# Splitting the broadcast of the sorted edge keys into two transfers, and the waits of the one-hot builder on them

A Trainium2 kernel in raw Bass, reviewed for correctness before it was run.

## The reference

~~~python
import numpy as np
import jax
import jax.numpy as jnp
def _softmax(x, axis=-1):
    return jax.nn.softmax(x, axis=axis)
def _gelu(x):
    return jax.nn.gelu(x, approximate=True)
def _silu(x):
    return jax.nn.silu(x)
def _sigmoid(x):
    return jax.nn.sigmoid(x)
def _layernorm(x, axis=-1, eps=1e-05):
    m = jnp.mean(x, axis=axis, keepdims=True)
    v = jnp.var(x, axis=axis, keepdims=True)
    return (x - m) / jnp.sqrt(v + eps)
def _scatter_add(tgt, idx, src, axis=0):
    return tgt.at[idx].add(src)
def _segment_sum(src, seg, n):
    return jax.ops.segment_sum(src, seg, n)
kernel_name = 'mk_gnn_resnorm_d2_gnn_r64_3adfcb'
def setup_inputs(seed: int=0):
    np.random.seed(seed)
    _w = jnp.asarray
    def _rec_inputs():
        import jax
        import jax.numpy as jnp
        _gk = jax.random.key(seed)
        x = -0.0003929 + 0.9999 * jax.random.normal(jax.random.fold_in(_gk, 1), (256, 1024), jnp.float32)
        src = jax.random.randint(jax.random.fold_in(_gk, 2), (8192,), 0, 256, jnp.int32)
        dst = jax.random.randint(jax.random.fold_in(_gk, 3), (8192,), 0, 256, jnp.int32)
        _o = jnp.argsort(dst, stable=True)
        src = src[_o]
        dst = dst[_o]
        return (x, src, dst)
    x, src, dst = _rec_inputs()
    def _L0_gnn_setup():
        import jax, jax.numpy as jnp
        import numpy as np
        NH, NO = (64, 192)
        N = NH + NO
        E_HH, E_OO, E_HO = (128, 640, 256)
        E = E_HH + E_OO + E_HO
        D = 1024
        key = jax.random.key(seed)
        ks = jax.random.split(key, 12)
        w = lambda k, s: jax.random.normal(k, s, jnp.float32) * 0.02
        return {'n_f': jax.random.normal(ks[0], (N, D), jnp.float32), 'W_hh': w(ks[1], (2 * D, D)), 'b_hh': jnp.zeros((D,), jnp.float32), 'W_oo': w(ks[2], (2 * D, D)), 'b_oo': jnp.zeros((D,), jnp.float32), 'W_ho': w(ks[3], (2 * D, D)), 'b_ho': jnp.zeros((D,), jnp.float32), 'W_a': w(ks[4], (D, 1)), 'b_a': jnp.zeros((1,), jnp.float32), 'W_hn': w(ks[5], (2 * D, D)), 'b_hn': jnp.zeros((D,), jnp.float32), 'W_on': w(ks[6], (2 * D, D)), 'b_on': jnp.zeros((D,), jnp.float32), 'edge_src': jax.random.randint(ks[7], (E,), 0, N, jnp.int32), 'edge_dst': jax.random.randint(ks[8], (E,), 0, N, jnp.int32)}
    _L0_gnn_all = _L0_gnn_setup()
    _L0_gnn_in = {k: v for k, v in _L0_gnn_all.items() if k in ('W_hh', 'b_hh', 'W_oo', 'b_oo', 'W_ho', 'b_ho', 'W_a', 'b_a', 'W_hn', 'b_hn', 'W_on', 'b_on')}
    del _L0_gnn_all
    def _L1_gnn_setup():
        import jax, jax.numpy as jnp
        import numpy as np
        NEG_SLOPE = 0.1
        EPS = 1e-05
        key = jax.random.key(seed)
        k1, k2, k3, k4, k5 = jax.random.split(key, 5)
        N, E, DIN, DOUT = (10000, 2500, 1024, 1024)
        x = jax.random.normal(k1, (N, DIN), dtype=jnp.float32)
        W = jax.random.normal(k2, (DIN, DOUT), dtype=jnp.float32) * 0.02
        a = jax.random.normal(k3, (1, 2 * DOUT), dtype=jnp.float32) * 0.02
        src = jax.random.randint(k4, (E,), 0, N, dtype=jnp.int64)
        dst = jax.random.randint(k5, (E,), 0, N, dtype=jnp.int64)
        return {'x': x, 'W': W, 'a': a, 'src': src, 'dst': dst}
    _L1_gnn_all = _L1_gnn_setup()
    _L1_gnn_in = {k: v for k, v in _L1_gnn_all.items() if k in ('W', 'a')}
    del _L1_gnn_all
    return {'x': x, 'src': src, 'dst': dst, 'L0_gnn_W_hh': _L0_gnn_in['W_hh'], 'L0_gnn_b_hh': _L0_gnn_in['b_hh'], 'L0_gnn_W_oo': _L0_gnn_in['W_oo'], 'L0_gnn_b_oo': _L0_gnn_in['b_oo'], 'L0_gnn_W_ho': _L0_gnn_in['W_ho'], 'L0_gnn_b_ho': _L0_gnn_in['b_ho'], 'L0_gnn_W_a': _L0_gnn_in['W_a'], 'L0_gnn_b_a': _L0_gnn_in['b_a'], 'L0_gnn_W_hn': _L0_gnn_in['W_hn'], 'L0_gnn_b_hn': _L0_gnn_in['b_hn'], 'L0_gnn_W_on': _L0_gnn_in['W_on'], 'L0_gnn_b_on': _L0_gnn_in['b_on'], 'L1_gnn_W': _L1_gnn_in['W'], 'L1_gnn_a': _L1_gnn_in['a']}
def reference(x, src, dst, L0_gnn_W_hh, L0_gnn_b_hh, L0_gnn_W_oo, L0_gnn_b_oo, L0_gnn_W_ho, L0_gnn_b_ho, L0_gnn_W_a, L0_gnn_b_a, L0_gnn_W_hn, L0_gnn_b_hn, L0_gnn_W_on, L0_gnn_b_on, L1_gnn_W, L1_gnn_a):
    import jax
    import jax.numpy as jnp
    def _L0_gnn_ref(n_f, W_hh, b_hh, W_oo, b_oo, W_ho, b_ho, W_a, b_a, W_hn, b_hn, W_on, b_on, edge_src, edge_dst):
        import jax, jax.numpy as jnp
        import numpy as np
        NH, NO = (64, 192)
        N = NH + NO
        E_HH, E_OO, E_HO = (128, 640, 256)
        E = E_HH + E_OO + E_HO
        D = 1024
        feat = jnp.concatenate([n_f[edge_src], n_f[edge_dst]], axis=1)
        e_hh = jax.nn.relu(feat[:E_HH] @ W_hh + b_hh)
        e_oo = jax.nn.relu(feat[E_HH:E_HH + E_OO] @ W_oo + b_oo)
        e_ho = jax.nn.relu(feat[E_HH + E_OO:] @ W_ho + b_ho)
        e_f = jnp.concatenate([e_hh, e_oo, e_ho], axis=0)
        logit = (e_f @ W_a + b_a)[:, 0]
        m = jax.lax.stop_gradient(jax.ops.segment_max(logit, edge_dst, num_segments=N))
        ex = jnp.exp(logit - m[edge_dst])
        den = jax.ops.segment_sum(ex, edge_dst, num_segments=N)
        alpha = ex / den[edge_dst]
        z_f = jax.ops.segment_sum(alpha[:, None] * n_f[edge_src], edge_dst, num_segments=N)
        nf2 = jnp.concatenate([n_f, z_f], axis=1)
        h_new = jax.nn.relu(nf2[:NH] @ W_hn + b_hn)
        o_new = jax.nn.relu(nf2[NH:] @ W_on + b_on)
        return jnp.concatenate([h_new, o_new], axis=0)
    def _L1_gnn_ref(x, W, a, src, dst):
        import jax, jax.numpy as jnp
        import numpy as np
        NEG_SLOPE = 0.1
        EPS = 1e-05
        N = x.shape[0]
        d = W.shape[1]
        h = x @ W
        a_l, a_r = (a[0, :d], a[0, d:])
        al = h @ a_l
        ar = h @ a_r
        e = jnp.exp(-jax.nn.leaky_relu(al[src] + ar[dst], negative_slope=NEG_SLOPE))
        rowsum = jax.ops.segment_sum(e, src, num_segments=N)
        h_prime = jax.ops.segment_sum(e[:, None] * h[dst], src, num_segments=N)
        h_prime = h_prime / (rowsum[:, None] + EPS)
        return jax.nn.elu(h_prime)
    x = _layernorm(x + _L0_gnn_ref(x, L0_gnn_W_hh, L0_gnn_b_hh, L0_gnn_W_oo, L0_gnn_b_oo, L0_gnn_W_ho, L0_gnn_b_ho, L0_gnn_W_a, L0_gnn_b_a, L0_gnn_W_hn, L0_gnn_b_hn, L0_gnn_W_on, L0_gnn_b_on, src, dst), axis=-1)
    x = _layernorm(x + _L1_gnn_ref(x, L1_gnn_W, L1_gnn_a, src, dst), axis=-1)
    return x
_drawn_inputs = setup_inputs
def setup_inputs(seed=0):
    import zlib
    import numpy as np
    out = dict(_drawn_inputs(seed))
    spreads = {'L0_gnn_b_hh': (0.0, 2.0),
     'L0_gnn_b_oo': (0.0, 2.0),
     'L0_gnn_b_ho': (0.0, 0.8),
     'L0_gnn_b_hn': (0.0, 0.1),
     'L0_gnn_b_on': (0.0, 0.1)}
    factors = {'L0_gnn_W_hh': 8.0, 'L0_gnn_W_oo': 8.0, 'L0_gnn_W_ho': 2.998, 'L0_gnn_W_a': 2.766}
    for name, (base, spread) in spreads.items():
        noise = np.random.default_rng([zlib.crc32(name.encode()), seed]).standard_normal(out[name].shape)
        drawn = base * np.exp(spread * noise) if base else spread * noise
        out[name] = jnp.asarray(drawn.astype(out[name].dtype))
    for name, factor in factors.items():
        out[name] = (out[name] * factor).astype(out[name].dtype)
    return out
~~~

## The kernel before

This version passed the check below.

Parts that the change does not touch are left out, as marked.

~~~python
from contextlib import ExitStack
import concourse.bass as bass
from concourse import mybir
P = 128
N = 256
D = 1024
E = 8192
NH = 64
E_HH, E_OO = 128, 640
E_ST = E_HH + E_OO
E_HO = E - E_ST
JH = E_HO // P
JS = JH // 2
JO = E_OO // P
Q = 64
NC = (N // Q) ** 2
U = 4
NT = -(-(JH + NC - 1) // U) * U
TURNS = NT // U
LAG = 6
KC = D // P
NS = 4
NB = 4
SLOPE, EPS_L1, EPS_LN = 0.1, 1e-5, 1e-5
BIG = 3.0e38
# ... lines 26 to 30 left out
ALU = mybir.AluOpType
ACT = mybir.ActivationFunctionType
AX = mybir.AxisListType.X
AXY = mybir.AxisListType.XY
def gnn_two_layers(nc, x, src, dst, W_hh, b_hh, W_oo, b_oo, W_ho, b_ho, W_a, b_a, W_hn, b_hn, W_on, b_on,
                   L1_W, L1_a, out):
    ctx = ExitStack()
    with ctx:
        def sb(name, shape, dt=F32, stack=ctx):
            return stack.enter_context(nc.sbuf_tensor(name, shape, dt))
        def sem(name):
            return ctx.enter_context(nc.semaphore(name))
# ... lines 43 to 115 left out
        sort.close()
        key_rows = sb("key_rows", [P, 2, NT * P], U8, regions)
        x_both = sb("x_both", [P, KC, 2, 2, Q], F32R, regions)
        top_static = sb("top_static", [P, 2, N], F32, regions)
        regions.close()
        last = ExitStack()
        PT = sb("PT", [P, 2, N], F32, last)
        zT_hi = sb("zT_hi", [P, KC, N], F32R, last)
        zT_lo = sb("zT_lo", [P, KC, N], F32R, last)
        z_both = sb("z_both", [P, KC, 2, 2, Q], F32R, last)
        bn_bc = sb("bn_bc", [P, 2, D], F32, last)
        x1 = sb("x1", [P, 2, D], F32, last)
        h1 = sb("h1", [P, 2, D], F32, last)
        y1 = sb("y1", [P, 2, D], F32, last)
        y2 = sb("y2", [P, 2, D], F32, last)
        last.close()
        soft = junk[:, 0, :].bitcast(F32)
        key_dram = nc.dram_tensor("key_rows_scratch", [2, NT, P], U8, kind="Internal").ap()
        ps = ctx.enter_context(nc.psum_tensor("ps", [P, 4096], F32))
        G0, G1 = ps[:, 0:2048], ps[:, 2048:4096]
        def flat(T, a=0, b=KC):
            return T[:, a:b, :].rearrange("p c n -> p (c n)")
        def bank(b):
            return ps[:, b * 512:(b + 1) * 512]
        x_in = sem("x_in")
        edges_in = sem("edges_in")
        hh_rows_in = sem("hh_rows_in")
        st_rows_in = sem("st_rows_in")
        consts_in = sem("consts_in")
        biases_in = sem("biases_in")
        w_in = [sem(f"w_in{i}") for i in range(NS)]
        hi_made = sem("hi_made")
        lo_made = sem("lo_made")
        lo_pool = sem("lo_pool")
        chunk_used = sem("chunk_used")
        pool_done = sem("pool_done")
        dve_done = sem("dve_done")
        setup_done = sem("setup_done")
        pe_step = sem("pe_step")
        act_step = sem("act_step")
        dve_step = sem("dve_step")
        placed = sem("placed")
        keys_out = sem("keys_out")
        keys_back = sem("keys_back")
        st_oh = sem("st_oh")
        st_made = sem("st_made")
        dist_made = sem("dist_made")
        oh_made = sem("oh_made")
        keys_staged = sem("keys_staged")
        gathered = sem("gathered")
        reduced = sem("reduced")
        ones_made = sem("ones_made")
        last_made = sem("last_made")
        sc_made = sem("sc_made")
        quarter_hi = sem("quarter_hi")
        scattered = sem("scattered")
        both_made = sem("both_made")
        out_in = sem("out_in")
        stream = [("hh", W_hh, k) for k in range(0, 2 * KC, 2)]
        stream += [("oo", W_oo, k) for k in range(0, 2 * KC, 2)]
        stream += [("ho", W_ho, k) for k in range(0, 2 * KC, 2)]
        for k in range(0, 2 * KC, 2):
            stream += [("hn", W_hn, k), ("on", W_on, k)]
        stream += [("l1", L1_W, k) for k in range(0, KC, 2)]
        chunks = [(name, k + i) for name, _, k in stream for i in range(2)]
        turn = {key: n for n, key in enumerate(chunks)}
        END = {"hh": 16, "ooA": 24, "ooB": 32, "hoA": 40, "hoB": 48, "updx": 64, "upd": 80, "h1": 88}
        UX = END["hoB"] + 12
        def by_pool(n):
            return NB < n < END["hh"] and n % 3 == 2 or END["ooB"] + NB <= n < UX and n % 2 == 1                 or n >= UX and n % 4 == 3
        def lo_count(n, pool):
            return sum(by_pool(m) == pool for m in range(n + 1))
        PE_STAGES = ["xT", "ghT0", "ghT1", "totals", "perm0", "perm1", "keysT", "hoB_0", "PT", "zT0", "zT1", "q1", "x1T0", "x1T1", "h_0", "albc", "hp0", "hp1"]
        ACT_STAGES = ["xT", "ghT0", "ghT1", "ooA_hi", "ooB_hi0", "ooB_hi1", "soft", "zT0", "both0", "zT1", "both1", "q0_low", "q1_low",
                      "sd0", "x1_0", "sd1", "x1T0", "x1T1", "h1_0", "h1_1", "lrelu", "elu0", "elu1", "sd2", "out0",
                      "sd3"]
        DVE_STAGES = ["tot", "xT", "ghT0", "ghT1", "slots", "tiles0", "steer", "D_hh", "ooA_b", "ooA_lo", "ooB_lo", "key0",
                      "tiles1", "D_oo", "keys", "hoA_b", "hoA_lo", "key_u8",  "hoB_lo", "maxima", "P", "PT", "zT0",
                      "zT1", "var0", "scale0", "var1", "x1_1", "x1T0", "x1T1", "al", "lr", "ET", "neg0", "neg1", "var2", "scale2", "var3",
                      "out1"]
        def pe_at(s):
            return PE_STAGES.index(s) + 1
        def act_at(s):
            return ACT_STAGES.index(s) + 1
        def dve_at(s):
            return DVE_STAGES.index(s) + 1
        block = ctx.enter_context(nc.Block())
        @block.sync
        def _(sp):
            for k, v in enumerate((src, dst)):
                sp.dma_start(st_row[:, k, 0:E_HH], v[0:E_HH].partition_broadcast(P)).then_inc(hh_rows_in, 16)
            sp.dma_start(x_nat[:], x.rearrange("(h p) d -> p h d", p=P)).then_inc(x_in, 16)
            for n, (name, W, k) in enumerate(stream):
                if n >= NS:
                    last_of = 2 * (n - NS) + 1
                    sp.wait_ge(lo_made, lo_count(last_of, False))
                    if lo_count(last_of, True):
                        sp.wait_ge(lo_pool, lo_count(last_of, True))
                sp.dma_start(W_raw[:, n % NS, :, :], W[k * P:(k + 2) * P, :].rearrange("(i p) d -> p i d", p=P)) \
                  .then_inc(w_in[n % NS], 16)
            sp.wait_ge(act_step, act_at("out0"))
            sp.dma_start(out[0:P, :], y2[:, 0, :]).then_inc(out_in, 16)
            sp.wait_ge(dve_step, dve_at("out1"))
            sp.dma_start(out[P:N, :], y2[:, 1, :]).then_inc(out_in, 16)
            sp.wait_ge(out_in, 32)
        @block.gpsimd
        def _(pool):
            mine = [0]
            def link(ins):
                mine[0] += 1
                ins.then_inc(pool_done, 1)
                pool.wait_ge(pool_done, mine[0])
            ga = nc.gpsimd
            exact = dict(allow_small_or_imprecise_dtypes=True)
            ga.memset(gate[:], 1.0).then_inc(pool_done, 1)
            ga.iota(irow[:], pattern=[[1, N + 1]], base=0, channel_multiplier=0, **exact).then_inc(pool_done, 1)
            ga.memset(ident[:], 0.0).then_inc(pool_done, 1)
            for h in range(2):
                ga.iota(pcol[:, 1 + h:2 + h], pattern=[[0, 1]], base=h * P, channel_multiplier=1, **exact) \
                  .then_inc(pool_done, 1)
            ga.memset(tri[:], 1.0).then_inc(pool_done, 1)
            ga.memset(ones_b[:], 1.0).then_inc(pool_done, 1)
            ga.memset(ones_f[:], 1.0).then_inc(pool_done, 1)
            ga.memset(zero_b[:], 0.0).then_inc(pool_done, 1)
            ga.memset(spare[:], 0.0).then_inc(pool_done, 1)
            ga.memset(eps_ln[:], EPS_LN).then_inc(pool_done, 1)
            pool.wait_ge(pool_done, 11)
            mine[0] = 11
            link(ga.affine_select(out=ident[:], in_=ident[:], compare_op=ALU.not_equal, fill=1.0, base=0,
                                  pattern=[[-1, P]], channel_multiplier=1))
            link(ga.affine_select(out=tri[:], in_=tri[:], compare_op=ALU.is_gt, fill=0.0, base=0,
                                  pattern=[[1, P]], channel_multiplier=-1))
            link(ga.memset(gate[:, :, 0:1], 0.0))
            for q in range(2):
                link(ga.iota(pcol[q * Q:(q + 1) * Q, 0:1], pattern=[[0, 1]], base=1, channel_multiplier=1, **exact))
            link(ga.tensor_scalar(pcol[:, 3:4], pcol[:, 0:1], -1.0, None, ALU.mult))
            ga.nop().then_inc(setup_done, 1)
            pool.wait_ge(hh_rows_in, 32)
            for k in range(2):
                for h in range(2):
                    ga.tensor_scalar(st_ohT[:, k, h, :], st_row[:, k, 0:P], pcol[:, 1 + h:2 + h], None,
                                     ALU.is_equal).then_inc(st_oh, 1)
            def oo_onehots(t):
                if t >= 3:
                    pool.wait_ge(gathered, t - 2)
                for k in range(2):
                    edges_of = st_row[:, k, E_HH:E_ST].rearrange("p (m t) -> p t m", t=JO)[:, t - 1, :]
                    for h in range(2):
                        ga.tensor_scalar(st_ohTr[:, t % 2, k, h, :], edges_of, pcol[:, 1 + h:2 + h], None,
                                         ALU.is_equal).then_inc(st_oh, 1)
            def place(s):
                cols = slice(s * JS, (s + 1) * JS)
                if s == 0:
                    pool.wait_ge(dve_step, dve_at("slots"))
                    link(ga.tensor_tensor(pos_oh[:], slot_f[:, 1, cols].unsqueeze(2).broadcast_to([P, JS, P]),
                                          irow[:, 0:P].unsqueeze(1).broadcast_to([P, JS, P]), ALU.subtract))
                    link(ga.tensor_scalar(pos_oh[:], pos_oh[:], 0.0, None, ALU.is_equal))
                pool.wait_ge(dve_step, dve_at(f"tiles{s}"))
                for k in range(2):
                    ins = ga.tensor_tensor(tile_val[:, :, k, :], tile_oh[:],
                                           val[:, k, cols].unsqueeze(2).broadcast_to([P, JS, NT]), ALU.mult)
                    link(ins)
                ga.nop().then_inc(placed, 1)
            def lows(a, b):
                for n in range(a, b):
                    if by_pool(n):
                        pool.wait_ge(hi_made, n + 1)
                        ga.tensor_tensor(W_lo[:, n % NB, :], W_raw[:, n // 2 % NS, n % 2, :],
                                         W_hi[:, n % NB, :].bitcast(F32), ALU.subtract).then_inc(lo_pool, 1)
            pool.wait_ge(st_rows_in, 32)
            oo_onehots(1)
            oo_onehots(2)
            lows(0, END["hh"])
            place(0)
            oo_onehots(3)
            oo_onehots(4)
            oo_onehots(5)
            place(1)
            def settle(n):
                ga.tensor_tensor(spare[0:1, n:n + 1], zero_b[0:1, 0:1], zero_b[0:1, 1:2], ALU.add)
            def ho_turn(i):
                first = isinstance(i, int)
                if not first:
                    pool.wait_ge(sc_made, 2 * U * i)
                pool.wait_ge(reduced, 1 + JO + U * (i + 1))
                if not first:
                    settle(0)
                ga.tensor_copy(keys_now[:], keys[:, 0:U, :] if first else keys[:, bass.ds(U * i, U), :])                   .then_inc(keys_staged, 1)
                pool.wait_ge(keys_staged, i + 1)
                for b in range(U):
                    if not first and b % 2 == 0:
                        pool.wait_ge(scattered, 1 + JO + U * (i - 1) + b + 2)
                        settle(1 + b)
                    ga.tensor_scalar(sc_r[:, b, 0, :], irow[:, 1:Q + 1], keys_now[:, b, 0:1],
                                     keys_now[:, b, 2:3], ALU.is_equal, ALU.mult).then_inc(sc_made, 1)
                    ga.tensor_scalar(sc_l[:, b, :], irow[:, 1:P + 1], keys_now[:, b, 1:2], None,
                                     ALU.is_equal).then_inc(sc_made, 1)
            lows(END["hh"], END["hoA"] + NB + 2)
            pool.wait_ge(dve_step, dve_at("key_u8"))
            pool.dma_start(key_dram.rearrange("k t m -> t k m"), key_u8[:]).then_inc(keys_out, 16)
            lows(END["hoA"] + NB + 2, END["hoA"] + NB + 4)
            pool.wait_ge(keys_out, 16)
            pool.dma_start(key_rows[:].rearrange("p k n -> p (k n)"),
                           key_dram.rearrange("k t m -> (k t m)").partition_broadcast(P)).then_inc(keys_back, 16)
            for q in range(2):
                for i, part in enumerate((xT_hi, xT_lo) if q == 0 else (xT_lo, xT_hi)):
                    ga.tensor_copy(x_both[:, :, q, i, :], part[:, :, q * Q:(q + 1) * Q]).then_inc(both_made, 1)
            lows(END["hoA"] + NB + 4, END["hoB"] + NB)
            ho_turn(0)
            with pool.Fori(1, TURNS - 1) as i:
                ho_turn(i)
            lows(END["hoB"] + NB, len(chunks))
        @block.scalar
        def _(act):
            sa = nc.scalar
            for k, v in enumerate((src, dst)):
                act.dma_start(edges[:, k, :], v[E_ST:E].rearrange("(p j) -> p j", p=P)).then_inc(edges_in, 16)
            for k, v in enumerate((src, dst)):
                act.dma_start(st_row[:, k, E_HH:], v[E_HH:E_ST].partition_broadcast(P)).then_inc(st_rows_in, 16)
            for k, v in enumerate((src, dst)):
                act.dma_start(st_col[:, k, 0:1], v[0:E_HH].rearrange("(p j) -> p j", p=P)).then_inc(consts_in, 16)
                act.dma_start(st_col[:, k, 1:], v[E_HH:E_ST].rearrange("(p j) -> p j", p=P)).then_inc(consts_in, 16)
            act.dma_start(wa_bc[:], W_a.rearrange("d o -> (d o)").partition_broadcast(P)).then_inc(consts_in, 16)
            act.dma_start(ba_bc[:], b_a.partition_broadcast(P)).then_inc(consts_in, 16)
            act.dma_start(bias_bc[:, 0, :], b_hh.partition_broadcast(P)).then_inc(biases_in, 16)
            act.dma_start(bias_bc[:, 1, :], b_oo.partition_broadcast(P)).then_inc(biases_in, 16)
            def high(n):
                act.wait_ge(w_in[n // 2 % NS], 16 * (n // 2 // NS + 1))
                if n >= NB:
                    act.wait_ge(chunk_used, n - NB + 1)
                sa.copy(W_hi[:, n % NB, :], W_raw[:, n // 2 % NS, n % 2, :]).then_inc(hi_made, 1)
            def highs(a, b):
                for n in range(a + NB, min(b + NB, len(chunks))):
                    high(n)
            act.wait_ge(pe_step, pe_at("xT"))
            sa.copy(flat(xT_hi), G0).then_inc(act_step, 1)
            for n in range(NB):
                high(n)
            for k in range(2):
                act.wait_ge(pe_step, pe_at(f"ghT{k}"))
                sa.copy(hh_hi[:, k, :, :].rearrange("p c n -> p (c n)"), G1[:, k * D:(k + 1) * D]).then_inc(act_step, 1)
            highs(0, END["ooA"])
            act.wait_ge(dve_step, dve_at("ooA_b"))
            sa.copy(Ao_tab[:, :, 0, :], G1.rearrange("p (h d) -> p h d", h=2)).then_inc(act_step, 1)
            highs(END["ooA"], END["ooB"] - 1)
            act.wait_ge(chunk_used, END["ooB"])
            for h in range(2):
                sa.copy(Bo_tab[:, h, 0, :], G0[:, h * D:(h + 1) * D]).then_inc(act_step, 1)
            act.wait_ge(dve_step, dve_at("D_hh"))
            act.dma_start(bias_bc[:, 0, :], b_ho.partition_broadcast(P)).then_inc(biases_in, 16)
            highs(END["ooB"] - 1, END["hoA"])
            def table_high(tab, acc, a, b):
                for q in range(a, b):
                    r = (q % 2) * Q
                    sa.copy(tab[0:Q, q, :], acc[r:r + Q, (q // 2) * D:(q // 2 + 1) * D]).then_inc(quarter_hi, 1)
            act.wait_ge(dve_step, dve_at("hoA_b"))
            table_high(A_tab, G1, 0, 4)
            for k in range(2):
                act.dma_start(bias_bc[:, k, :], L1_a[0, k * D:(k + 1) * D].partition_broadcast(P)) \
                   .then_inc(biases_in, 16)
            highs(END["hoA"], END["hoA"] + NB)
            act.wait_ge(pe_step, pe_at("hoB_0"))
            table_high(B_tab, G0, 0, 2)
            highs(END["hoA"] + NB, END["hoB"] - 1)
            act.wait_ge(chunk_used, END["hoB"])
            table_high(B_tab, G0, 2, 4)
            def distance(t, b):
                k = key_rows[:, :, t * P:(t + 1) * P] if isinstance(t, int) else key_rows[:, :, bass.ds(t * P, P)]
                sa.activation(oh_dist[:, b, :, :], k, ACT.Abs, bias=pcol[:, 3:4]).then_inc(dist_made, 1)
            def onehot(t, b):
                act.wait_ge(dist_made, t + 1)
                if not isinstance(t, int) or t >= 1:
                    act.wait_ge(oh_made, t)
                    act.wait_ge(gathered, JO + t - 1)
                sa.activation(oh[:, b, :, :], oh_dist[:, b, :, :], ACT.Relu, bias=1.0, scale=-1.0) \
                  .then_inc(oh_made, 1)
            act.wait_ge(keys_back, 16)
            distance(0, 0)
            onehot(0, 0)
            distance(1, 1)
            high(END["hoB"] + NB - 1)
            with act.Fori(1, NT // 2) as i:
                onehot(2 * i - 1, 1)
                distance(2 * i, 0)
                onehot(2 * i, 0)
                distance(2 * i + 1, 1)
            onehot(NT - 1, 1)
            act.wait_ge(gathered, JO + NT)
            act.dma_start(bn_bc[0:Q, 0, :], b_hn.partition_broadcast(Q)).then_inc(biases_in, 16)
            act.dma_start(bn_bc[Q:P, 0, :], b_on.partition_broadcast(Q)).then_inc(biases_in, 16)
            act.dma_start(bn_bc[:, 1, :], b_on.partition_broadcast(P)).then_inc(biases_in, 16)
            highs(END["hoB"], UX - NB)
            act.wait_ge(dve_step, dve_at("maxima"))
            for h in range(2):
                ins = sa.activation(S_log[:, :, h, :], S_log[:, :, h, :], ACT.Exp, bias=small[:, h:h + 1])
            ins.then_inc(act_step, 1)
            highs(UX - NB, UX)
            for s in range(2):
                act.wait_ge(pe_step, pe_at(f"zT{s}"))
                sa.copy(flat(zT_hi, 4 * s, 4 * s + 4), G0[:, 0:D]).then_inc(act_step, 1)
                act.wait_ge(act_step, act_at(f"zT{s}"))
                for q in range(2):
                    ins = sa.copy(z_both[:, 4 * s:4 * s + 4, q, q, :],
                                  zT_hi[:, 4 * s:4 * s + 4, q * Q:(q + 1) * Q])
                ins.then_inc(act_step, 1)
                highs(UX + 2 * s, UX + 2 * s + 2)
            highs(UX + 4, END["upd"] - 2)
            def deviation(h):
                sa.activation(warm[:, 2 + h:3 + h], small[:, 41 + 2 * h:42 + 2 * h], ACT.Sqrt, bias=eps_ln[:, 0:1])                   .then_inc(act_step, 1)
            def warm_up(func, to):
                sa.activation(warm[:, to:to + 1], eps_ln[:, 0:1], func)
            warm_up(ACT.Sqrt, 0)
            act.wait_ge(chunk_used, END["upd"] - 2)
            sa.copy(y2[0:Q, 0, :], G0[Q:P, D:2 * D]).then_inc(act_step, 1)
            act.wait_ge(pe_step, pe_at("q1"))
            sa.copy(y2[Q:P, 0, :], G1[0:Q, 0:D]).then_inc(act_step, 1)
            highs(END["upd"] - 2, END["upd"])
            def normalise_first_half(dest):
                sa.activation(dest, y1[:, 0, :], ACT.Identity, bias=small[:, 10:11], scale=small[:, 8:9])                   .then_inc(act_step, 1)
            act.wait_ge(dve_step, dve_at("var0"))
            deviation(0)
            act.wait_ge(dve_step, dve_at("scale0"))
            normalise_first_half(x1[:, 0, :])
            act.wait_ge(dve_step, dve_at("var1"))
            deviation(1)
            for h in range(2):
                act.wait_ge(pe_step, pe_at(f"x1T{h}"))
                sa.copy(xT_hi[:, :, h * P:(h + 1) * P], G0[:, h * D:(h + 1) * D].rearrange("p (c n) -> p c n", n=P))                   .then_inc(act_step, 1)
            highs(END["upd"], END["h1"])
            warm_up(ACT.Exp, 1)
            act.wait_ge(pe_step, pe_at("h_0"))
            sa.copy(h1[:, 0, :], G1[:, 0:D]).then_inc(act_step, 1)
            act.wait_ge(chunk_used, END["h1"])
            sa.copy(h1[:, 1, :], G1[:, D:2 * D]).then_inc(act_step, 1)
            act.wait_ge(dve_step, dve_at("lr"))
            sa.activation(PT[:], PT[:], ACT.Exp, scale=-1.0).then_inc(act_step, 1)
            for h in range(2):
                act.wait_ge(dve_step, dve_at(f"neg{h}"))
                sa.activation(y1[:, h, :], G1[:, h * D:(h + 1) * D], ACT.Relu, scale=small[:, 6 + h:7 + h])
                sa.activation(y2[:, h, :], y2[:, h, :], ACT.Exp).then_inc(act_step, 1)
            warm_up(ACT.Sqrt, 0)
            act.wait_ge(dve_step, dve_at("var2"))
            deviation(0)
            act.wait_ge(dve_step, dve_at("scale2"))
            normalise_first_half(y2[:, 0, :])
            act.wait_ge(dve_step, dve_at("var3"))
            deviation(1)
        @block.vector
        def _(dve):
            v = nc.vector
            mine = [0]
            def link(ins):
                mine[0] += 1
                ins.then_inc(dve_done, 1)
                dve.wait_ge(dve_done, mine[0])
            said = [0]
            def stage(name):
                assert DVE_STAGES[said[0]] == name, name
                said[0] += 1
                v.nop().then_inc(dve_step, 1)
            def low(n):
                if not by_pool(n):
                    dve.wait_ge(hi_made, n + 1)
                    v.tensor_tensor(W_lo[:, n % NB, :], W_raw[:, n // 2 % NS, n % 2, :],
                                    W_hi[:, n % NB, :].bitcast(F32), ALU.subtract).then_inc(lo_made, 1)
            def lows(a, b):
                for n in range(a, b):
                    low(n)
            dve.wait_ge(edges_in, 32)
            link(v.tensor_scalar(e_i[:, 0, :, :], edges[:], 6, None, ALU.logical_shift_right))
            link(v.tensor_scalar(e_i[:, 1, :, :], edges[:], Q - 1, None, ALU.bitwise_and))
            link(v.scalar_tensor_tensor(cls[:], e_i[:, 0, 0, :], 4.0, e_i[:, 0, 1, :], ALU.mult, ALU.add))
            link(v.tensor_scalar(val[:], e_i[:, 1, :, :], 1.0, None, ALU.add))
            dve.wait_ge(setup_done, 1)
            link(v.tensor_tensor(cls_oh[:], cls[:].unsqueeze(1).broadcast_to([P, NC, JH]),
                                 irow[:, 0:NC].unsqueeze(2).broadcast_to([P, NC, JH]), ALU.is_equal))
            link(v.tensor_tensor_scan(cum[:].rearrange("p c j -> p (c j)"), gate[:].rearrange("p c j -> p (c j)"),
                                      cls_oh[:].rearrange("p c j -> p (c j)"), 0.0, ALU.mult, ALU.add))
            link(v.tensor_copy(tot[:], cum[:, :, JH - 1]))
            stage("tot")
            dve.wait_ge(act_step, act_at("xT"))
            link(v.tensor_tensor(flat(xT_lo), G0, flat(xT_hi).bitcast(F32), ALU.subtract))
            stage("xT")
            lows(0, NB)
            for k in range(2):
                dve.wait_ge(act_step, act_at(f"ghT{k}"))
                link(v.tensor_tensor(hh_lo[:, k, :, :].rearrange("p c n -> p (c n)"), G1[:, k * D:(k + 1) * D],
                                     hh_hi[:, k, :, :].rearrange("p c n -> p (c n)").bitcast(F32), ALU.subtract))
                stage(f"ghT{k}")
            dve.wait_ge(pe_step, pe_at("totals"))
            pre, allc = bank(2)[:, 0:NC], bank(2)[:, NC:2 * NC]
            link(v.tensor_scalar(cwi[:, 0, :], allc, float(P - 1), None, ALU.add))
            link(v.tensor_scalar(cwi[:, 1, :], cwi[:, 0, :], 7, None, ALU.logical_shift_right))
            link(v.tensor_copy(cw[:, 0, :], cwi[:, 1, :]))
            link(v.memset(cw[:, 5, :], 1.0))
            link(v.tensor_tensor_scan(cw[:, 1, :], cw[:, 5, :], cw[:, 0, :], 0.0, ALU.mult, ALU.add))
            link(v.tensor_tensor(cw[:, 2, :], cw[:, 1, :], cw[:, 0, :], ALU.subtract))
            link(v.tensor_scalar(cw[:, 3, :], cw[:, 2, :], float(P), -1.0, ALU.mult, ALU.add))
            link(v.tensor_tensor(cw[:, 4, :], cw[:, 3, :], pre, ALU.add))
            low(NB)
            link(v.tensor_tensor(cum[:], cum[:], cw[:, 4, :].unsqueeze(2).broadcast_to([P, NC, JH]), ALU.add))
            link(v.tensor_tensor(cum[:], cum[:], cls_oh[:], ALU.mult))
            low(NB + 1)
            link(v.tensor_reduce(slot[:], cum[:].rearrange("p c j -> p j c"), AX, ALU.add))
            link(v.tensor_copy(slot_i[:, 0, :], slot[:]))
            link(v.tensor_scalar(slot_i[:, 1, :], slot_i[:, 0, :], 7, None, ALU.logical_shift_right))
            link(v.tensor_scalar(slot_i[:, 2, :], slot_i[:, 0, :], P - 1, None, ALU.bitwise_and))
            link(v.tensor_copy(slot_f[:], slot_i[:, 1:3, :]))
            stage("slots")
            lows(NB + 2, END["hh"] + NB)
            def tiles(s):
                link(v.tensor_tensor(tile_oh[:], slot_f[:, 0, s * JS:(s + 1) * JS].unsqueeze(2)
                                     .broadcast_to([P, JS, NT]), irow[:, 0:NT].unsqueeze(1)
                                     .broadcast_to([P, JS, NT]), ALU.is_equal))
                stage(f"tiles{s}")
            def places(s):
                link(v.tensor_tensor(pos_oh[:], slot_f[:, 1, s * JS:(s + 1) * JS].unsqueeze(2)
                                     .broadcast_to([P, JS, P]), irow[:, 0:P].unsqueeze(1)
                                     .broadcast_to([P, JS, P]), ALU.is_equal))
            def static_logit(t):
                if t == 0:
                    acc = G0[:, 0:D]
                    dve.wait_ge(chunk_used, END["hh"])
                    dve.wait_ge(biases_in, 32)
                    dve.wait_ge(consts_in, 96)
                    link(v.tensor_copy(st_colf[:], st_col[:]))
                    link(v.tensor_tensor(acc, acc, bias_bc[:, 0, :], ALU.add))
                else:
                    acc = G1[:, (t % 2) * D:(t % 2 + 1) * D]
                    dve.wait_ge(gathered, t)
                link(v.scalar_tensor_tensor(junk[:, 0, :], acc, 0.0, wa_bc[:], ALU.max, ALU.mult,
                                            accum_out=st_logit[:, t:t + 1]))
                v.nop().then_inc(reduced, 1)
            def split_logits(a, b):
                link(v.tensor_copy(part_b[:, 0, a:b], st_logit[:, a:b]))
                link(v.tensor_copy(part_f[:, 0, a:b], part_b[:, 0, a:b]))
                link(v.tensor_tensor(rest[:, a:b], st_logit[:, a:b], part_f[:, 0, a:b], ALU.subtract))
                link(v.tensor_copy(part_b[:, 1, a:b], rest[:, a:b]))
                link(v.tensor_copy(part_f[:, 1, a:b], part_b[:, 1, a:b]))
                link(v.tensor_tensor(part_f[:, 2, a:b], rest[:, a:b], part_f[:, 1, a:b], ALU.subtract))
            def static_operands(t):
                if t >= 1:
                    dve.wait_ge(scattered, t)
                v.tensor_scalar(st_scl[:], irow[:, 0:N], st_colf[:, 1, t:t + 1], None, ALU.is_equal)
                v.tensor_scalar(st_one[:], irow[:, 0:N], st_colf[:, 0, t:t + 1], None, ALU.is_equal)
                for r in range(3):
                    ins = v.tensor_scalar(st_scr[:, r, :], irow[:, 0:N], st_colf[:, 0, t:t + 1],
                                          part_f[:, r, t:t + 1], ALU.is_equal, ALU.mult)
                link(ins)
                v.nop().then_inc(st_made, 1)
            def take_sums(kind, logits, counts):
                C, L = (T[:, kind, :, :].rearrange("p h (q n) -> p (h q) n", q=counts.shape[1] // 2)
                        for T in (S_cnt, S_log))
                link(v.tensor_copy(C, counts))
                link(v.tensor_copy(L, logits))
            def mean_logits(kind):
                Cf, Lf = (T[:, kind, :, :].rearrange("p h n -> p (h n)") for T in (S_cnt, S_log))
                link(v.tensor_scalar(soft, Cf, 1.0, None, ALU.max))
                link(v.reciprocal(soft, soft))
                link(v.tensor_tensor(Lf, Lf, soft, ALU.mult))
                link(v.tensor_scalar(soft, Cf, 0.0, -BIG, ALU.is_equal, ALU.mult))
                link(v.scalar_tensor_tensor(Lf, Lf, ba_bc[:, 0:1], soft, ALU.add, ALU.add))
            static_logit(0)
            low(END["hh"] + NB)
            split_logits(0, 1)
            static_operands(0)
            link(v.tensor_tensor(cle[:], cw[:, 1, :].unsqueeze(1).broadcast_to([P, NT, NC]),
                                 irow[:, 0:NT].unsqueeze(2).broadcast_to([P, NT, NC]), ALU.is_le))
            low(END["hh"] + NB + 1)
            tiles(0)
            low(END["hh"] + NB + 2)
            link(v.tensor_reduce(tcls[:, 0, :], cle[:], AX, ALU.add))
            link(v.tensor_scalar(tcls_i[:, 0, :], tcls[:, 0, :], float(NC - 1), None, ALU.min))
            link(v.tensor_scalar(tcls_i[:, 1, :], tcls_i[:, 0, :], 2, None, ALU.logical_shift_right))
            link(v.tensor_scalar(tcls_i[:, 2, :], tcls_i[:, 0, :], 3, None, ALU.bitwise_and))
            link(v.tensor_scalar(tcls_i[:, 3, :], tcls_i[:, 2, :], 1, None, ALU.bitwise_and))
            link(v.tensor_scalar(tcls_i[:, 4, :], tcls_i[:, 2, :], 1, None, ALU.logical_shift_right))
            low(END["hh"] + NB + 3)
            link(v.scalar_tensor_tensor(tcls_i[:, 0, :], tcls_i[:, 4, :], 4.0, tcls_i[:, 1, :], ALU.mult, ALU.add))
            link(v.memset(steer[:], 0))
            for c in range(2):
                link(v.tensor_scalar(steer[0:1, 0:NT, c], tcls_i[0:1, 1 + c, :], float(D), None, ALU.mult))
# ... lines 598 to 1051 left out
_INS = ['x', 'src', 'dst', 'L0_gnn_W_hh', 'L0_gnn_b_hh', 'L0_gnn_W_oo', 'L0_gnn_b_oo', 'L0_gnn_W_ho', 'L0_gnn_b_ho',
        'L0_gnn_W_a', 'L0_gnn_b_a', 'L0_gnn_W_hn', 'L0_gnn_b_hn', 'L0_gnn_W_on', 'L0_gnn_b_on', 'L1_gnn_W', 'L1_gnn_a']
def kernel(**inputs):
# ... lines 1055 to 1060 left out
    for name in _INS:
        a = _np.ascontiguousarray(inputs[name])
        arrays[f"in_{name}_dram"] = a
        args.append(nc.dram_tensor(f"in_{name}_dram", a.shape, _mybir.dt.from_np(a.dtype), kind="ExternalInput").ap())
    args.append(nc.dram_tensor("out_0_dram", (N, D), F32, kind="ExternalOutput").ap())
# ... lines 1066 to 1069 left out
~~~

## The change

The sorted keys go out to a DRAM scratch and come back replicated on all 128 partitions as `key_rows`, from which ScalarE builds one-hot gather operands tile by tile. The change brings back the first two tiles in a small transfer and the other 74 in a second one. ScalarE can then prepare its first two tiles as soon as the small transfer lands, and waits for the rest only before its loop. Both transfers are also issued earlier, ahead of one group of GpSimd's weight subtractions.

~~~diff
--- before.py
+++ after.py
@@ -312,12 +312,13 @@
                                      ALU.is_equal).then_inc(sc_made, 1)
             lows(END["hh"], END["hoA"] + NB + 2)
             pool.wait_ge(dve_step, dve_at("key_u8"))
             pool.dma_start(key_dram.rearrange("k t m -> t k m"), key_u8[:]).then_inc(keys_out, 16)
+            pool.wait_ge(keys_out, 16)
+            for a, b in ((0, 2), (2, NT)):
+                pool.dma_start(key_rows[:, :, a * P:b * P],
+                               key_dram[:, a:b, :].rearrange("k t m -> k (t m)").partition_broadcast(P))                     .then_inc(keys_back, 16)
             lows(END["hoA"] + NB + 2, END["hoA"] + NB + 4)
-            pool.wait_ge(keys_out, 16)
-            pool.dma_start(key_rows[:].rearrange("p k n -> p (k n)"),
-                           key_dram.rearrange("k t m -> (k t m)").partition_broadcast(P)).then_inc(keys_back, 16)
             for q in range(2):
                 for i, part in enumerate((xT_hi, xT_lo) if q == 0 else (xT_lo, xT_hi)):
                     ga.tensor_copy(x_both[:, :, q, i, :], part[:, :, q * Q:(q + 1) * Q]).then_inc(both_made, 1)
             lows(END["hoA"] + NB + 4, END["hoB"] + NB)
@@ -393,8 +394,9 @@
             distance(0, 0)
             onehot(0, 0)
             distance(1, 1)
             high(END["hoB"] + NB - 1)
+            act.wait_ge(keys_back, 32)
             with act.Fori(1, NT // 2) as i:
                 onehot(2 * i - 1, 1)
                 distance(2 * i, 0)
                 onehot(2 * i, 0)
~~~

## The check

The check is the build for the chip, then a run in the instruction-level simulator with its race detector on. The run must end, and the outputs must be finite and agree with the reference within bounds. The ways it can end:

A. it passes
B. a data race: two accesses to the same memory (SBUF, PSUM or DRAM) that nothing orders, a PSUM bank conflict among them
C. a semaphore race: a wait that different increments can meet, or an increment or clear that is not ordered with a wait and can change what the wait sees
D. deadlock or hang: instructions wait on each other for ever, whether the build finds the cycle, the simulator stops, or the run times out
E. NaN or inf turns up in an output or on the way
F. wrong values: finite, but they differ from the reference by more than the check allows
G. a read of memory that was never written or still holds another tile's data, or an access out of bounds
H. the build refuses the kernel: no space, an operand or instruction that the hardware rules do not allow, or a check of the builder such as low-precision accumulation
I. the chip stops the program with an error

## The review, before the run

**Sizes.** `JH` is 58 and `NC` is 16, so `NT` is 76 and `key_rows` is [128, 2, 9728] bytes. The pieces cover columns 0–255 and 256–9727 of each `k`, with no gap or overlap.

**Shapes.** `key_dram[:, a:b, :]` keeps `t` and `m` mergeable, so `k (t m)` is legal. With the broadcast it is [128, 2, (b-a)*128], the same as `key_rows[:, :, a * P:b * P]`. The last dimension is contiguous and both sides are U8. A two-dimensional `partition_broadcast` is new in the lines shown, which leaves a small build risk.

**DRAM scratch.** `pool.wait_ge(keys_out, 16)` still stands between the write of `key_dram` and both reads. `keys_out` has one producer and one increment of 16. Safe.

**Reuse of the memory under `key_rows`.** It is allocated after `sort.close()`, so it may lie over sorting buffers. The transfer used to follow `lows(46, 48)`, whose only GpSimd chunk is 47 and which waits for `hi_made` of 48. That indirect ordering is gone. What remains is `key_u8`, at the end of the sort chain (placement, permutation, transposes), and `keys_out`, which covers the reader of `key_u8`. The allocations are not shown, but the sort data should be dead by then.

**Deadlock.** The moved wait depends only on GpSimd's own DMA, already issued after `dve_at("key_u8")`. The increments reach 32 and ScalarE's largest wait is 32. No cycle.

**Tile coverage.** `distance(0, 0)` and `distance(1, 1)` read columns 0–255, which belong to the first piece. The loop runs `i` from 1 to 37 and reads tiles 2–75. `act.wait_ge(keys_back, 32)` precedes it and requires both pieces in full. Safe.

**The semaphore `keys_back`.** This place deserves the least trust. Both DMAs go out back to back from GpSimd, with no wait between them, and each does `.then_inc(keys_back, 16)`. ScalarE then does `act.wait_ge(keys_back, 16)` and reads columns 0–255.

The wait means "the first piece has landed", but the count does not say that. The Trainium skill's "DMA: Bandwidth & Descriptors" page says that up to 16 engines each add one when their share lands, that two DMAs through one queue are not ordered in completion, and that in-flight transfers need one semaphore each. For example, 15 engines may finish piece one while one that has finished both pieces adds its second increment: the count is 16 with one share of piece one missing. A completion of piece two alone would also satisfy the wait.

Issue order on GpSimd does not close this, and no other wait on ScalarE orders piece one before `distance(0, 0)`. The old code had one DMA and one wait of 16, which was unambiguous.

The visible unchanged code avoids the pattern. `hh_rows_in`, `edges_in`, `st_rows_in` and `out_in` each take two DMAs and are waited on at 32. `consts_in` takes six and is waited on at 96. Weight slots have separate semaphores `w_in[n % NS]`. So the previous pass does not show that a partial wait over concurrent DMAs is accepted.

A race detector should reject the wait of 16 because either transfer's increments can meet it. It might instead report the unordered write of `key_rows` against ScalarE's read. If it treats one queue as completing in order, the kernel passes, since the simulated values would be right. A second semaphore for the second piece would remove the ambiguity.

**Numerics.** The same bytes reach the same addresses, and arithmetic is unchanged.

Chances: A 0.18, B 0.09, C 0.66, D 0.01, E 0.01, F 0.01, G 0.02, H 0.02, I 0.00.

Forecast: C.

## The result

The version failed with a semaphore race.

~~~text
SemaphoreRace: Activation (I-561) waits for semaphore $122 keys_back >= 16, which can be met by Pool (I-278) (incremented it to 16) and also by Pool (I-279) (incremented it to 32): on hardware the wait may pass after either.
~~~

## The repair

A later version passed the same check. Against the failing version:

~~~diff
--- before.py
+++ after.py
@@ -150,18 +150,19 @@
         chunk_used = sem("chunk_used")
         pool_done = sem("pool_done")
         dve_done = sem("dve_done")
         setup_done = sem("setup_done")
         pe_step = sem("pe_step")
         act_step = sem("act_step")
         dve_step = sem("dve_step")
         placed = sem("placed")
         keys_out = sem("keys_out")
+        first_keys_back = sem("first_keys_back")
         keys_back = sem("keys_back")
         st_oh = sem("st_oh")
         st_made = sem("st_made")
         dist_made = sem("dist_made")
         oh_made = sem("oh_made")
         keys_staged = sem("keys_staged")
         gathered = sem("gathered")
         reduced = sem("reduced")
         ones_made = sem("ones_made")
@@ -310,19 +311,19 @@
                                      keys_now[:, b, 2:3], ALU.is_equal, ALU.mult).then_inc(sc_made, 1)
                     ga.tensor_scalar(sc_l[:, b, :], irow[:, 1:P + 1], keys_now[:, b, 1:2], None,
                                      ALU.is_equal).then_inc(sc_made, 1)
             lows(END["hh"], END["hoA"] + NB + 2)
             pool.wait_ge(dve_step, dve_at("key_u8"))
             pool.dma_start(key_dram.rearrange("k t m -> t k m"), key_u8[:]).then_inc(keys_out, 16)
             pool.wait_ge(keys_out, 16)
             for a, b in ((0, 2), (2, NT)):
                 pool.dma_start(key_rows[:, :, a * P:b * P],
-                               key_dram[:, a:b, :].rearrange("k t m -> k (t m)").partition_broadcast(P))                     .then_inc(keys_back, 16)
+                               key_dram[:, a:b, :].rearrange("k t m -> k (t m)").partition_broadcast(P))                     .then_inc(keys_back if a else first_keys_back, 16)
             lows(END["hoA"] + NB + 2, END["hoA"] + NB + 4)
             for q in range(2):
                 for i, part in enumerate((xT_hi, xT_lo) if q == 0 else (xT_lo, xT_hi)):
                     ga.tensor_copy(x_both[:, :, q, i, :], part[:, :, q * Q:(q + 1) * Q]).then_inc(both_made, 1)
             lows(END["hoA"] + NB + 4, END["hoB"] + NB)
             ho_turn(0)
             with pool.Fori(1, TURNS - 1) as i:
                 ho_turn(i)
             lows(END["hoB"] + NB, len(chunks))
@@ -384,24 +385,24 @@
                 k = key_rows[:, :, t * P:(t + 1) * P] if isinstance(t, int) else key_rows[:, :, bass.ds(t * P, P)]
                 sa.activation(oh_dist[:, b, :, :], k, ACT.Abs, bias=pcol[:, 3:4]).then_inc(dist_made, 1)
             def onehot(t, b):
                 act.wait_ge(dist_made, t + 1)
                 if not isinstance(t, int) or t >= 1:
                     act.wait_ge(oh_made, t)
                     act.wait_ge(gathered, JO + t - 1)
                 sa.activation(oh[:, b, :, :], oh_dist[:, b, :, :], ACT.Relu, bias=1.0, scale=-1.0) \
                   .then_inc(oh_made, 1)
-            act.wait_ge(keys_back, 16)
+            act.wait_ge(first_keys_back, 16)
             distance(0, 0)
             onehot(0, 0)
             distance(1, 1)
             high(END["hoB"] + NB - 1)
-            act.wait_ge(keys_back, 32)
+            act.wait_ge(keys_back, 16)
             with act.Fori(1, NT // 2) as i:
                 onehot(2 * i - 1, 1)
                 distance(2 * i, 0)
                 onehot(2 * i, 0)
                 distance(2 * i + 1, 1)
             onehot(NT - 1, 1)
             act.wait_ge(gathered, JO + NT)
             act.dma_start(bn_bc[0:Q, 0, :], b_hn.partition_broadcast(Q)).then_inc(biases_in, 16)
             act.dma_start(bn_bc[Q:P, 0, :], b_on.partition_broadcast(Q)).then_inc(biases_in, 16)
~~~

## Which parts matter

Each of these was run through the same check:

- only the part of the repair at lines 159 to 159 (from `keys_back = sem("keys_back")`) of the failing version: failed with a semaphore race, as before
- only the part of the repair at lines 398 to 398 (from `act.wait_ge(keys_back, 32)`) of the failing version: failed with a semaphore race, as before
- the repair without its part at lines 319 to 319 (from `key_dram[:, a:b, :].rearrange("k t m -> k (t m)").partition_broadcast(`) of the failing version: deadlocked ("DeadlockException: Deadlock detected! / simulate(): machine quiescent with 30 timeline(s) still parked — deadlock: /   core 0 I-1150: parked on SemWait { wait: SyncWait { sync_type: semaphore, id: 129, ant_name: Some("gathered"), wait_mode: sem_ge_imm, wait_value: Some(6), wait_reg: None }, receive_overhead_ns: 7 }")
- the repair without its part at lines 393 to 393 (from `act.wait_ge(keys_back, 16)`) of the failing version: passed the check
- the repair without its part at lines 398 to 398 (from `act.wait_ge(keys_back, 32)`) of the failing version: deadlocked ("DeadlockException: Deadlock detected! / simulate(): machine quiescent with 25 timeline(s) still parked — deadlock: /   core 0 I-1152: parked on SemWait { wait: SyncWait { sync_type: semaphore, id: 129, ant_name: Some("gathered"), wait_mode: sem_ge_imm, wait_value: Some(7), wait_reg: None }, receive_overhead_ns: 7 }")

## Why

**Fault.** One semaphore carries two concurrent DMAs, and a wait tries to pick out the first. GpSimd's loop `for a, b in ((0, 2), (2, NT)):` issues two transfers with no wait between them, each ending in `.then_inc(keys_back, 16)`. ScalarE then executes `act.wait_ge(keys_back, 16)` and reads columns 0–255 through `distance(0, 0)` and `distance(1, 1)`.

**How the message arises.** In issue order the first transfer brings the count to 16 and the second brings it to 32. Those are the two Pool instructions named, I-278 and I-279. The wait of 16 is meant for the first transfer, but nothing stops increments of the second from filling the count. `act.wait_ge(keys_back, 32)` is not ambiguous, since it needs every increment of both. The message names only the wait at 16.

**What the repair does.** It adds `first_keys_back`, sends each transfer's increments to its own semaphore, and makes each ScalarE wait ask for 16 on one semaphore with one producer. Each threshold then has one meaning. This is a cure, not only a silencing of the check.

**What the parts show** (line numbers of the failing version):

- Line 159 alone only declares the new semaphore, and the race remains.
- Line 398 alone lowers the second wait to 16. Both transfers still increment `keys_back` and the first wait is unchanged, so the race remains.
- Without line 319, nothing increments `first_keys_back`. In code order ScalarE's wait on it precedes `onehot(0, 0)`, so ScalarE stops before any one-hot. `JO` is 640 / 128 = 5, so `gathered >= 6` asks for the first edge tile, which cannot come.
- Without line 398, `keys_back` ends at 16 while ScalarE asks for 32. In code order that wait comes after `onehot(0, 0)` and before the loop. One tile can be gathered, and `gathered >= 7` asks for the second. The tool prints one parked timeline in each case; its engine and the code that increments `gathered` are not shown, so those links are inferred from the counts.
- Without line 393 the check passes. ScalarE then waits for `keys_back >= 16` twice, which only the second transfer can meet.

Lines 159, 319 and 398 together are therefore enough for the check, and 319 is the line that separates the producers. Line 398 must accompany it so that the new count can be reached.

Line 393 is not needed for the check. It makes the order explicit: the read of the first two tiles waits for the transfer that wrote them. It also keeps the early start, because without it ScalarE waits for the large transfer before tile 0.

**What is not at fault.** The split itself, the two-dimensional `partition_broadcast`, and the move ahead of `lows(END["hoA"] + NB + 2, END["hoA"] + NB + 4)` all stay in the passing version.

**Not settled.** The run without line 393 shows that the check accepts reads of the first piece ordered only by the second transfer's semaphore. It does not show why. Whether a `first_keys_back` wait alone, with the loop's wait removed, would be reported as a data race was not run.

## On a chip

The fault could do harm on a chip: the Trainium skill's "DMA: Bandwidth & Descriptors" page says that a wait over two in-flight DMAs sharing a semaphore can pass early, and reports stale partitions seen that way on trn2. Here `distance(0, 0)` or `distance(1, 1)` would turn old bytes into wrong one-hots with no error. By the code the second transfer moves 18944 bytes per partition against 512, so one engine would have to finish its large share before another finishes its small one; that is permitted but looks rare, and no chip run is shown.

## The review in hindsight

The forecast was right. The deciding step was counting the increments that can meet each wait: two DMAs of 16 with nothing between them, a wait of 16 in front of the first reads and a wait of 32 later. The comparison with `hh_rows_in`, `edges_in`, `st_rows_in`, `out_in` and `consts_in`, all waited on at their full totals, showed that in the lines printed the earlier pass said nothing about a partial wait over DMAs in flight together. The second semaphore it proposed is what the repair adds.

One sentence needs a limit: "A completion of piece two alone would also satisfy the wait." That is true of the count, and the tool message says as much, but it is not clearly harmful. By the skill's account an engine's semaphore write lands after that engine's earlier writes, so a full set of increments from piece two on the same 16 engines would imply that piece one had landed. On a chip the version without line 393 would rest on just that order; the check accepted it without showing why. The mixed count in the review, 15 shares of piece one plus a second increment from one engine, is the kind of case that matters.

## What to carry to other kernels

When one DMA is split into pieces so that a consumer can start early, give each piece its own semaphore: a wait below the total of several in-flight DMAs does not say which of them landed. Then recount every threshold on the old semaphore, because moving one producer away lowers its final value; here a wait left at 32 deadlocked. A wait on a semaphore that no instruction increments deadlocks too, so change the producer and the waits together.
